# Node phase of a two-part GNN kernel: four-block groups split into early and late halves on PE, ScalarE and VectorE, with the late half's normalisation moved one step later

A Trainium2 kernel in raw Bass, reviewed for correctness before it was run.

## The reference

~~~python
import numpy as np
import jax
import jax.numpy as jnp
def _softmax(x, axis=-1):
    return jax.nn.softmax(x, axis=axis)
def _gelu(x):
    return jax.nn.gelu(x, approximate=True)
def _silu(x):
    return jax.nn.silu(x)
def _sigmoid(x):
    return jax.nn.sigmoid(x)
def _layernorm(x, axis=-1, eps=1e-05):
    m = jnp.mean(x, axis=axis, keepdims=True)
    v = jnp.var(x, axis=axis, keepdims=True)
    return (x - m) / jnp.sqrt(v + eps)
def _scatter_add(tgt, idx, src, axis=0):
    return tgt.at[idx].add(src)
def _segment_sum(src, seg, n):
    return jax.ops.segment_sum(src, seg, n)
kernel_name = 'mk_gnn_resnorm_d2_gnn_r32_285f93'
def setup_inputs(seed: int=0):
    np.random.seed(seed)
    _w = jnp.asarray
    def _rec_inputs():
        import jax
        import jax.numpy as jnp
        _gk = jax.random.key(seed)
        x = -0.0005121 + 1.001 * jax.random.normal(jax.random.fold_in(_gk, 1), (50000, 64), jnp.float32)
        src = jax.random.randint(jax.random.fold_in(_gk, 2), (50000,), 0, 50000, jnp.int32)
        dst = jax.random.randint(jax.random.fold_in(_gk, 3), (50000,), 0, 50000, jnp.int32)
        _o = jnp.argsort(dst, stable=True)
        src = src[_o]
        dst = dst[_o]
        edge_attr_64 = -9.77346e-05 + 0.999888 * jax.random.normal(jax.random.fold_in(_gk, 12), (50000, 64), jnp.float32)
        return (x, src, dst, edge_attr_64)
    x, src, dst, edge_attr_64 = _rec_inputs()
    def _L0_gnn_setup():
        import jax, jax.numpy as jnp
        import numpy as np
        N = 50000
        E = 25000
        D = 64
        L = 3
        LN_EPS = 1e-05
        def _transformer_conv(x, src, dst, edge_attr, Wq, bq, Wk, bk, Wv, bv, We, Ws, bs):
            q = x @ Wq + bq
            k = x @ Wk + bk
            v = x @ Wv + bv
            e = edge_attr @ We
            kj = k[src] + e
            alpha = jnp.sum(q[dst] * kj, axis=-1) / jnp.sqrt(jnp.float32(D))
            amax = jax.ops.segment_max(alpha, dst, num_segments=N)
            p = jnp.exp(alpha - amax[dst])
            denom = jax.ops.segment_sum(p, dst, num_segments=N)
            w = p / denom[dst]
            msg = (v[src] + e) * w[:, None]
            agg = jax.ops.segment_sum(msg, dst, num_segments=N)
            return agg + x @ Ws + bs
        def _layer_norm(x, gamma, beta):
            mu = jnp.mean(x, axis=-1, keepdims=True)
            var = jnp.mean(jnp.square(x - mu), axis=-1, keepdims=True)
            return (x - mu) * jax.lax.rsqrt(var + LN_EPS) * gamma + beta
        key = jax.random.key(seed)
        ks = jax.random.split(key, 16)
        s = 1.0 / np.sqrt(D)
        node_attr = jax.random.normal(ks[0], (N, D), dtype=jnp.float32)
        edge_attr = jax.random.normal(ks[1], (E, D), dtype=jnp.float32)
        edge_index = jax.random.randint(ks[2], (2, E), 0, N, dtype=jnp.int32)
        mk = lambda k: jax.random.normal(k, (L, D, D), dtype=jnp.float32) * s
        return {'node_attr': node_attr, 'edge_index': edge_index, 'edge_attr': edge_attr, 'Wq': mk(ks[3]), 'bq': jnp.zeros((L, D), jnp.float32), 'Wk': mk(ks[4]), 'bk': jnp.zeros((L, D), jnp.float32), 'Wv': mk(ks[5]), 'bv': jnp.zeros((L, D), jnp.float32), 'We': mk(ks[6]), 'Ws': mk(ks[7]), 'bs': jnp.zeros((L, D), jnp.float32), 'ln_gamma': jnp.ones((L - 1, D), jnp.float32), 'ln_beta': jnp.zeros((L - 1, D), jnp.float32)}
    _L0_gnn_all = _L0_gnn_setup()
    _L0_gnn_in = {k: v for k, v in _L0_gnn_all.items() if k in ('Wq', 'bq', 'Wk', 'bk', 'Wv', 'bv', 'We', 'Ws', 'bs', 'ln_gamma', 'ln_beta')}
    del _L0_gnn_all
    def _L1_gnn_setup():
        import jax, jax.numpy as jnp
        import numpy as np
        N_NODES = 50000
        N_EDGES = 25000
        DIM = 64
        N_HEADS = 4
        def _scatter_softmax(scores, dst, n_nodes):
            m = jax.ops.segment_max(scores, dst, num_segments=n_nodes)
            m = jnp.maximum(m, jnp.float32(-1000000000.0))
            ex = jnp.exp(scores - m[dst])
            denom = jax.ops.segment_sum(ex, dst, num_segments=n_nodes)
            return ex / (denom[dst] + 1e-09)
        key = jax.random.key(seed)
        ks = jax.random.split(key, 7)
        x = jax.random.normal(ks[0], (N_NODES, DIM), dtype=jnp.float32)
        Wq = jax.random.normal(ks[1], (DIM, DIM), dtype=jnp.float32) / np.sqrt(DIM)
        Wk = jax.random.normal(ks[2], (DIM, DIM), dtype=jnp.float32) / np.sqrt(DIM)
        Wv = jax.random.normal(ks[3], (DIM, DIM), dtype=jnp.float32) / np.sqrt(DIM)
        Wo = jax.random.normal(ks[4], (DIM, DIM), dtype=jnp.float32) / np.sqrt(DIM)
        src = jax.random.randint(ks[5], (N_EDGES,), 0, N_NODES, dtype=jnp.int32)
        dst = jax.random.randint(ks[6], (N_EDGES,), 0, N_NODES, dtype=jnp.int32)
        return {'x': x, 'Wq': Wq, 'Wk': Wk, 'Wv': Wv, 'Wo': Wo, 'src': src, 'dst': dst}
    _L1_gnn_all = _L1_gnn_setup()
    _L1_gnn_in = {k: v for k, v in _L1_gnn_all.items() if k in ('Wq', 'Wk', 'Wv', 'Wo')}
    del _L1_gnn_all
    return {'x': x, 'src': src, 'dst': dst, 'edge_attr_64': edge_attr_64, 'L0_gnn_Wq': _L0_gnn_in['Wq'], 'L0_gnn_bq': _L0_gnn_in['bq'], 'L0_gnn_Wk': _L0_gnn_in['Wk'], 'L0_gnn_bk': _L0_gnn_in['bk'], 'L0_gnn_Wv': _L0_gnn_in['Wv'], 'L0_gnn_bv': _L0_gnn_in['bv'], 'L0_gnn_We': _L0_gnn_in['We'], 'L0_gnn_Ws': _L0_gnn_in['Ws'], 'L0_gnn_bs': _L0_gnn_in['bs'], 'L0_gnn_ln_gamma': _L0_gnn_in['ln_gamma'], 'L0_gnn_ln_beta': _L0_gnn_in['ln_beta'], 'L1_gnn_Wq': _L1_gnn_in['Wq'], 'L1_gnn_Wk': _L1_gnn_in['Wk'], 'L1_gnn_Wv': _L1_gnn_in['Wv'], 'L1_gnn_Wo': _L1_gnn_in['Wo']}
def reference(x, src, dst, edge_attr_64, L0_gnn_Wq, L0_gnn_bq, L0_gnn_Wk, L0_gnn_bk, L0_gnn_Wv, L0_gnn_bv, L0_gnn_We, L0_gnn_Ws, L0_gnn_bs, L0_gnn_ln_gamma, L0_gnn_ln_beta, L1_gnn_Wq, L1_gnn_Wk, L1_gnn_Wv, L1_gnn_Wo):
    import jax
    import jax.numpy as jnp
    def _L0_gnn_ref(node_attr, edge_index, edge_attr, Wq, bq, Wk, bk, Wv, bv, We, Ws, bs, ln_gamma, ln_beta):
        import jax, jax.numpy as jnp
        import numpy as np
        N = 50000
        E = 25000
        D = 64
        L = 3
        LN_EPS = 1e-05
        def _transformer_conv(x, src, dst, edge_attr, Wq, bq, Wk, bk, Wv, bv, We, Ws, bs):
            q = x @ Wq + bq
            k = x @ Wk + bk
            v = x @ Wv + bv
            e = edge_attr @ We
            kj = k[src] + e
            alpha = jnp.sum(q[dst] * kj, axis=-1) / jnp.sqrt(jnp.float32(D))
            amax = jax.ops.segment_max(alpha, dst, num_segments=N)
            p = jnp.exp(alpha - amax[dst])
            denom = jax.ops.segment_sum(p, dst, num_segments=N)
            w = p / denom[dst]
            msg = (v[src] + e) * w[:, None]
            agg = jax.ops.segment_sum(msg, dst, num_segments=N)
            return agg + x @ Ws + bs
        def _layer_norm(x, gamma, beta):
            mu = jnp.mean(x, axis=-1, keepdims=True)
            var = jnp.mean(jnp.square(x - mu), axis=-1, keepdims=True)
            return (x - mu) * jax.lax.rsqrt(var + LN_EPS) * gamma + beta
        src, dst = (edge_index[0], edge_index[1])
        x = node_attr
        for i in range(L):
            x = _transformer_conv(x, src, dst, edge_attr, Wq[i], bq[i], Wk[i], bk[i], Wv[i], bv[i], We[i], Ws[i], bs[i])
            x = jax.nn.relu(x)
            if i < L - 1:
                x = _layer_norm(x, ln_gamma[i], ln_beta[i])
        return jax.nn.log_softmax(x, axis=1)
    def _L1_gnn_ref(x, Wq, Wk, Wv, Wo, src, dst):
        import jax, jax.numpy as jnp
        import numpy as np
        N_NODES = 50000
        N_EDGES = 25000
        DIM = 64
        N_HEADS = 4
        def _scatter_softmax(scores, dst, n_nodes):
            m = jax.ops.segment_max(scores, dst, num_segments=n_nodes)
            m = jnp.maximum(m, jnp.float32(-1000000000.0))
            ex = jnp.exp(scores - m[dst])
            denom = jax.ops.segment_sum(ex, dst, num_segments=n_nodes)
            return ex / (denom[dst] + 1e-09)
        N, D = x.shape
        H = N_HEADS
        Dh = D // H
        q = (x @ Wq).reshape(N, H, Dh)
        k = (x @ Wk).reshape(N, H, Dh)
        v = (x @ Wv).reshape(N, H, Dh)
        scores = jnp.einsum('ehd,ehd->eh', q[dst], k[src]) / jnp.sqrt(jnp.float32(Dh))
        alpha = _scatter_softmax(scores, dst, N)
        agg = jax.ops.segment_sum(alpha[:, :, None] * v[src], dst, num_segments=N)
        return agg.reshape(N, D) @ Wo
    edge_index = jnp.stack([src, dst])
    x = _layernorm(x + _L0_gnn_ref(x, edge_index, edge_attr_64, L0_gnn_Wq, L0_gnn_bq, L0_gnn_Wk, L0_gnn_bk, L0_gnn_Wv, L0_gnn_bv, L0_gnn_We, L0_gnn_Ws, L0_gnn_bs, L0_gnn_ln_gamma, L0_gnn_ln_beta), axis=-1)
    x = _layernorm(x + _L1_gnn_ref(x, L1_gnn_Wq, L1_gnn_Wk, L1_gnn_Wv, L1_gnn_Wo, src, dst), axis=-1)
    return x
_drawn_inputs = setup_inputs
def setup_inputs(seed=0):
    import zlib
    import numpy as np
    out = dict(_drawn_inputs(seed))
    spreads = {'L0_gnn_bq': (0.0, 0.1),
     'L0_gnn_bk': (0.0, 0.1),
     'L0_gnn_bv': (0.0, 0.1),
     'L0_gnn_bs': (0.0, 0.1),
     'L0_gnn_ln_gamma': (1.0, 0.2),
     'L0_gnn_ln_beta': (0.0, 0.1)}
    factors = {}
    for name, (base, spread) in spreads.items():
        noise = np.random.default_rng([zlib.crc32(name.encode()), seed]).standard_normal(out[name].shape)
        drawn = base * np.exp(spread * noise) if base else spread * noise
        out[name] = jnp.asarray(drawn.astype(out[name].dtype))
    for name, factor in factors.items():
        out[name] = (out[name] * factor).astype(out[name].dtype)
    return out
~~~

## The kernel before

This version passed the check below.

Parts that the change does not touch are left out, as marked.

~~~python
from contextlib import ExitStack
import concourse.bass as bass
from concourse import mybir
F32 = mybir.dt.float32
BF16 = mybir.dt.bfloat16
I32 = mybir.dt.int32
ALU = mybir.AluOpType
ACT = mybir.ActivationFunctionType
AX = mybir.AxisListType
P = 128
D = 64
C = 4
MAPC = 14
NODEC = 8
GROUP = 4
SPLIT = 112
NEVER = -1.0e30
SKIP = 1 << 20
HEADW = 16
LAYERS = (0, 1, 2, 3)
class Half:
    def __init__(self, i, par):
# ... lines 23 to 31 left out
class Signal:
    def __init__(self, sem, halves, step=1, layers=LAYERS):
        self.sem, self.halves, self.step, self.layers = sem, halves, step, layers
    def at(self, layer, k, n=None):
        before = self.halves * sum(x < layer for x in self.layers)
        return k * self.step + (before * self.step + (self.step if n is None else n))
class Landing:
    def __init__(self, sems, halves, step=16, layers=LAYERS):
        self.sem, self.halves, self.step, self.layers = sems, halves, step, layers
    def at(self, layer, i):
        before = self.halves // 2 * sum(x < layer for x in self.layers)
        return i * self.step + (before + 1) * self.step
def wait(eng, sem, value):
    if not isinstance(value, int) or value > 0:
        eng.wait_ge(sem, value)
def after(eng, signal, layer, h):
    wait(eng, signal.sem, signal.at(layer, h.k))
def landed(eng, landing, layer, h):
    wait(eng, landing.sem[h.par], landing.at(layer, h.i))
def run(eng, halves, step, lo, hi):
    start, stop = 3, (halves - 3) // 2
    for s in range(lo, 2 * start):
# ... lines 54 to 63 left out
def gnn_kernel(nc, x, src, dst, edge_attr, Wq, bq, Wk, bk, Wv, bv, We, Ws, bs, gamma, beta, Wq1, Wk1, Wv1, Wo1, out):
    N, E = x.shape[0], src.shape[0]
    COLS = -(-E // (P * 2 * C)) * 2 * C
    HALVES = COLS // C
    EP = P * COLS
    LASTC = E - (P - 1) * COLS
    FULL = LASTC // C
    MAPH = COLS // MAPC
    BLOCK = P * NODEC
    BLOCKS = -(-N // BLOCK)
    TAILP = (N - (BLOCKS - 1) * BLOCK) // NODEC
    RUN = -(-N // P)
    while N % RUN:
        RUN += 1
    NH = D // HEADW
    R = D + NH
    assert LASTC % C == 0 and LASTC > 0 and COLS % MAPC == 0 and MAPH % 2 == 0 and HALVES % 2 == 0
    assert (BLOCKS - 1) * BLOCK + TAILP * NODEC == N and E % 16 == 0
    rows = [x] + [nc.dram_tensor(f"rows{l}", (N + EP, D), F32, kind="Internal").ap() for l in (1, 2, 3)]
    acc_d = nc.dram_tensor("acc_rows", (EP, D), F32, kind="Internal").ap()
    skip_d = nc.dram_tensor("skip_rows", (EP, D), F32, kind="Internal").ap()
    x0_d = nc.dram_tensor("x_at_dst", (EP, D), F32, kind="Internal").ap()
    etail_d = nc.dram_tensor("edge_tail", ((P - SPLIT) * COLS, D), F32, kind="Internal").ap()
    dpad = nc.dram_tensor("dst_padded", (EP + 2,), I32, kind="Internal").ap()
    where_d = nc.dram_tensor("row_of_node", (N, 1), I32, kind="Internal").ap()
    def by_edge(t):
        return t.rearrange("(p j) d -> p j d", p=P)
    with ExitStack() as ctx:
        def sb(name, shape, dt=F32):
            return ctx.enter_context(nc.sbuf_tensor(name, shape, dt))
        def sem(name):
            return ctx.enter_context(nc.semaphore(name))
# ... lines 96 to 111 left out
        M = sb("M", [P, NH, COLS + 1])
        S = sb("S", [P, NH, COLS + 1])
# ... lines 114 to 132 left out
        T = sb("T", [P, 2, C, 2, D])
# ... lines 134 to 169 left out
        psT = [ctx.enter_context(nc.psum_tensor(f"psT{i}", [P, 512], F32)) for i in (0, 1)]
        psX = [ctx.enter_context(nc.psum_tensor(f"psX{i}", [P, 512], F32)) for i in (0, 1)]
        psKV = [ctx.enter_context(nc.psum_tensor(f"psKV{i}", [P, 512], F32)) for i in (0, 1)]
        psQ = [ctx.enter_context(nc.psum_tensor(f"psQ{i}", [P, 512], F32)) for i in (0, 1)]
        with ExitStack() as tmp:
            def ts(name, shape, dt=F32):
                return tmp.enter_context(nc.sbuf_tensor(name, shape, dt))
# ... lines 177 to 210 left out
            with nc.Block() as block:
                @block.sync
                def _(sp):
# ... lines 214 to 229 left out
                    for part in range(3):
                        for c in range(C):
                            for l in range(3):
                                sp.dma_start(bias3[part:part + 1, l, :, c, :],
                                             bsplit[0:1, part, l, :].rearrange("o (t d) -> o t d", t=2)).then_inc(bias_in, 16)
                    sp.wait_ge(bias_in, 16 * 9 * C)
                @block.gpsimd
# ... lines 237 to 320 left out
        with ExitStack() as tmp:
            def ts(name, shape, dt=F32):
                return tmp.enter_context(nc.sbuf_tensor(name, shape, dt))
# ... lines 324 to 341 left out
            GROUPS = BLOCKS // GROUP
            assert BLOCKS % GROUP == 1
            psA, psB = psT + psX, psQ + psKV
            class NodeSignal:
                def __init__(self, name, steps):
                    self.sem, self.steps = sem(name), steps
                def at(self, group, t, blk):
                    if isinstance(group, int) and group == GROUPS:
                        return GROUPS * GROUP * self.steps + t + 1
                    return group * (GROUP * self.steps) + (GROUP * t + blk + 1)
                def wait(self, eng, group, t, blk):
                    wait(eng, self.sem, self.at(group, t, blk))
            n_tr, n_ev, n_mm, n_relu = (NodeSignal(s, 3) for s in ("n_tr", "n_ev", "n_mm", "n_relu"))
            n_val = NodeSignal("n_val", 4)
            n_cen, n_sq, n_var, n_lv, n_rstd = (NodeSignal(s, 4) for s in ("n_cen", "n_sq", "n_var", "n_lv", "n_rstd"))
            n_z, n_ez, n_es, n_ln = (NodeSignal(s, 1) for s in ("n_z", "n_ez", "n_es", "n_ln"))
            n_link = sem("n_link")
            nld = [sem(f"nld_{b}") for b in range(GROUP)]
            nst = [[sem(f"nst{t}_{b}") for b in range(GROUP)] for t in range(4)]
            map_in = [sem("map_in_a"), sem("map_in_b")]
            map_done = [sem("map_done_a"), sem("map_done_b")]
            map_kept = [sem("map_kept_a"), sem("map_kept_b")]
            pool_step = sem("pool_step")
            def block_rows(t, group, blk):
                if isinstance(group, int) and group == GROUPS:
                    return t[GROUPS * GROUP * BLOCK:N, :].rearrange("(p c) d -> p c d", c=NODEC)
                v = t[0:GROUPS * GROUP * BLOCK, :].rearrange("(b p c) d -> b p (c d)", p=P, c=NODEC)
                return v[bass.ds(GROUP * group + blk, 1), :, :].rearrange("b p (c d) -> (b p) c d", c=NODEC)
            def parts(group):
                return TAILP if isinstance(group, int) and group == GROUPS else P
            def blocks(group):
                return range(1 if isinstance(group, int) and group == GROUPS else GROUP)
            def over_groups(eng, body):
                body(0)
                with eng.Fori(1, GROUPS - 1) as i:
                    body(i)
                body(GROUPS - 1)
                body(GROUPS)
            with nc.Block() as block:
                @block.sync
                def _(sp):
                    W1 = MAPH // 2
                    for phase in (0, 1):
                        def ring(i, par):
                            cols = bass.ds((2 * i + par) * MAPC, MAPC)
                            wait(sp, map_done[par], (i + phase * W1) * (16 * MAPC))
                            if phase == 0:
                                sp.dma_start(mapidx[:, par, :], end_i[:, cols]).then_inc(map_in[par], 16)
                                sp.dma_start(mapval[:, par, :], pos_i[:, cols]).then_inc(map_in[par], 16)
                                return
                            if not (isinstance(i, int) and i == 0):
                                sp.dma_start(row_i[:, bass.ds((2 * i + par - 2) * MAPC, MAPC)],
                                             mapval[:, par, :]).then_inc(map_kept[par], 16)
                                wait(sp, map_kept[par], i * 16)
                            sp.dma_start(mapidx[:, par, :], src_i[:, cols]).then_inc(map_in[par], 16)
                        for par in (0, 1):
# ... lines 398 to 429 left out
                def _(pe):
                    def turn(i, t, b):
                        if t == 0:
                            pe.wait_ge(nld[b], i * 16 + 16)
                        else:
                            n_val.wait(pe, i, t - 1, b)
                        source = nx[:, b] if t == 0 else nval[:, b, t - 1]
                        for g in range(NODEC // 2):
                            ins = nc.tensor.transpose(psA[b][:, g * P:(g + 1) * P],
                                                      source[:, 2 * g:2 * g + 2, :].rearrange("p c d -> p (c d)"), ident[:, :])
                        ins.then_inc(n_tr.sem, 1)
                    def skip_term(i, t, b):
                        n_ev.wait(pe, i, t, b)
                        for g in range(NODEC // C):
                            nc.tensor.matmul(psB[b][:, g * C * D:(g + 1) * C * D], ones3[:, :], bias3[:, t, 1, :, D:2 * D],
                                             start=(g == 0), stop=False)
                        for g in range(NODEC // 2):
                            ins = nc.tensor.matmul(psB[b][:, g * P:(g + 1) * P], nT[:, b, g * P:(g + 1) * P],
                                                   wqs[:, t, :, D:2 * D], start=False, stop=(g == NODEC // 2 - 1))
                        ins.then_inc(n_mm.sem, 1)
                    def body(i):
                        for t in range(3):
                            for b in blocks(i):
                                turn(i, t, b)
                                if b > 0:
                                    skip_term(i, t, b - 1)
                            skip_term(i, t, b)
                    over_groups(pe, body)
                @block.scalar
                def _(act):
                    act.preload_act_table_set("natural_log_exp_and_others")
                    def load(i, b):
                        act.dma_start(nx[0:parts(i), b, :, :], block_rows(x, i, b)).then_inc(nld[b], 16)
                    def store(i, t):
                        for b in blocks(i):
                            n_val.wait(act, i, t, b)
                            act.dma_start(block_rows(out if t == 3 else rows[t + 1], i, b),
                                          nval[0:parts(i), b, t, :, :]).then_inc(nst[t][b], 16)
                    def relu(i, t, b):
                        n_mm.wait(act, i, t, b)
                        nc.scalar.activation(na[:, b], psB[b][:, :].rearrange("p (c d) -> p c d", d=D), ACT.Relu).then_inc(n_relu.sem, 1)
                    def body(i):
                        for t in range(4):
                            if t < 3:
                                for b in blocks(i):
                                    n_tr.wait(act, i, t, b)
                                    nc.scalar.copy(nT[:, b, :], psA[b][:, :]).then_inc(n_ev.sem, 1)
                                    if b > 0:
                                        relu(i, t, b - 1)
                                relu(i, t, b)
                            if t > 0:
                                store(i, t - 1)
                            elif not isinstance(i, int) or i > 0:
                                store(i - 1, 3)
                            if t == 2:
                                for b in blocks(i):
                                    n_z.wait(act, i, 0, b)
                                    nc.scalar.activation(nb[:, b], na[:, b], ACT.Exp).then_inc(n_ez.sem, 1)
                                for b in blocks(i):
                                    n_es.wait(act, i, 0, b)
                                    nc.scalar.activation(nsmall[:, b, 0, :], nsmall[:, b, 1, :], ACT.Ln).then_inc(n_ln.sem, 1)
                            for b in blocks(i):
                                n_cen.wait(act, i, t, b)
                                if t == 2 and not (isinstance(i, int) and (i == GROUPS or i == GROUPS - 1 and b > 0)):
                                    load(i + 1, b)
                                nc.scalar.activation(nsq[:, b], ncen[:, b], ACT.Square).then_inc(n_sq.sem, 1)
                            for b in blocks(i):
                                n_var.wait(act, i, t, b)
                                nc.scalar.activation(nlnv[:, b, :], nvar[:, b, :], ACT.Ln, bias=eps[:, 0:1], scale=1.0 / D).then_inc(n_lv.sem, 1)
                            for b in blocks(i):
                                n_lv.wait(act, i, t, b)
                                nc.scalar.activation(nrstd[:, b, :], nlnv[:, b, :], ACT.Exp, scale=-0.5).then_inc(n_rstd.sem, 1)
                    for b in range(GROUP):
                        load(0, b)
                    over_groups(act, body)
                    store(GROUPS, 3)
                    for t in range(4):
                        for b in range(GROUP):
                            act.wait_ge(nst[t][b], 16 * (GROUPS + (b == 0)))
                @block.vector
                def _(dve):
                    LINKS = 11
                    tt, tsc = nc.vector.tensor_tensor, nc.vector.tensor_scalar
                    def body(i):
                        n = [0]
                        first = i * (GROUP * LINKS)
                        def count(ins):
                            n[0] += 1
                            ins.then_inc(n_link, 1)
                            return n[0]
                        def need(step):
                            dve.wait_ge(n_link, first + step)
                        def wide(small):
                            return small.unsqueeze(2).broadcast_to([P, NODEC, D])
                        for t in range(4):
                            h = [na[:, b] if t < 3 else nval[:, b, 2] for b in blocks(i)]
                            if t == 2:
                                maxima = []
                                for b in blocks(i):
                                    n_relu.wait(dve, i, t, b)
                                    maxima.append(count(nc.vector.reduce_max(nsmall[:, b, 0, :], h[b], AX.X)))
                                for b in blocks(i):
                                    need(maxima[b])
                                    tt(h[b], h[b], wide(nsmall[:, b, 0, :]), ALU.subtract).then_inc(n_z.sem, 1)
                                for b in blocks(i):
                                    n_ez.wait(dve, i, 0, b)
                                    nc.vector.reduce_sum(nsmall[:, b, 1, :], nb[:, b], AX.X).then_inc(n_es.sem, 1)
                                logs = []
                                for b in blocks(i):
                                    n_ln.wait(dve, i, 0, b)
                                    logs.append(count(tt(nb[:, b], h[b], wide(nsmall[:, b, 0, :]), ALU.subtract)))
                                last = []
                                for b in blocks(i):
                                    need(logs[b])
                                    last.append(count(tt(na[:, b], nb[:, b], nx[:, b], ALU.add)))
                            sums, means = [], []
                            for b in blocks(i):
                                if t < 2:
                                    n_relu.wait(dve, i, t, b)
                                elif t == 2:
                                    need(last[b])
                                else:
                                    n_val.wait(dve, i, 2, b)
                                sums.append(count(nc.vector.reduce_sum(nsmall[:, b, 0, :], h[b], AX.X)))
                                if b > 0:
                                    need(sums[b - 1])
                                    means.append(count(tsc(nsmall[:, b - 1, 1, :], nsmall[:, b - 1, 0, :], 1.0 / D, None, ALU.mult)))
                            need(sums[-1])
                            means.append(count(tsc(nsmall[:, b, 1, :], nsmall[:, b, 0, :], 1.0 / D, None, ALU.mult)))
                            for b in blocks(i):
                                need(means[b])
                                tt(ncen[:, b], h[b], wide(nsmall[:, b, 1, :]), ALU.subtract).then_inc(n_cen.sem, 1)
                            for b in blocks(i):
                                n_sq.wait(dve, i, t, b)
                                nc.vector.reduce_sum(nvar[:, b, :], nsq[:, b], AX.X).then_inc(n_var.sem, 1)
                            for b in blocks(i):
                                n_rstd.wait(dve, i, t, b)
                                wait(dve, nst[t][b], i * 16)
                                tt(nval[:, b, t], ncen[:, b], wide(nrstd[:, b, :]), ALU.mult).then_inc(n_val.sem, 1)
                        assert n[0] == len(blocks(i)) * LINKS
                    over_groups(dve, body)
        chain = {}
        lead_x, xs_ready = signal("lead_x", (1, 2, 3)), signal("xs_ready", (1, 2, 3))
        gathered, gathered_x = landing("gathered", step=16 * C), landing("gathered_x", (0,), 16 * C)
        edges_in, x0_in = landing("edges_in", (0, 1, 2), 32), landing("x0_in", (2,))
        acc_out, skip_out, rows_out = landing("acc_out"), landing("skip_out", (0, 1, 2)), landing("rows_out", (0, 1, 2))
        x0_out, out_done = landing("x0_out", (0,)), landing("out_done", (3,), 16 * C)
        idx_ready, transposed, fT_ready = signal("idx_ready"), signal("transposed"), signal("fT_ready")
        xT_ready, kv_ready, q_ready, qs_ready = signal("xT_ready", (0, 1, 2)), signal("kv_ready"), signal("q_ready"), signal("qs_ready")
        prod_done, alpha_done, floor_done = signal("prod_done"), signal("alpha_done"), signal("floor_done", (3,))
        max_done, dif0_done, dif_ready, exp_ready = (signal(s) for s in ("max_done", "dif0_done", "dif_ready", "exp_ready"))
        sum_done, pv_done, seps_done, sinv_done = signal("sum_done"), signal("pv_done"), signal("seps_done"), signal("sinv_done")
        carried, acc_step = signal("carried", (3,), C), signal("acc_step", step=C)
        norm_done, added, relu_done = signal("norm_done"), signal("added"), signal("relu_done", (0, 1, 2))
        agT_made, agT_ready, wo_ready = signal("agT_made", (3,)), signal("agT_ready", (3,)), signal("wo_ready", (3,))
        hmax_done, z_ready, ez_ready, esum_ready = (signal(s, (2,)) for s in ("hmax_done", "z_ready", "ez_ready", "esum_ready"))
        ln_ready, lsm_done, res_done = (signal(s, (2,)) for s in ("ln_ready", "lsm_done", "res_done"))
        res_ready = signal("res_ready", (3,))
        fsum_done = signal("fsum_done", (2, 3))
        mean_done, cen_ready, rmask_done = (signal(s) for s in ("mean_done", "cen_ready", "rmask_done"))
        square_done, lnv_done, rstd_ready, value_ready = (signal(s) for s in ("square_done", "lnv_done", "rstd_ready", "value_ready"))
# ... lines 591 to 609 left out
        for l in LAYERS:
            H = NH if l == 3 else 1
            F = D // H
            RL = D + H
            SCALE = float(F) ** -0.5
            lag = 3
            G = 2 * D if l < 3 else D
# ... lines 617 to 620 left out
            def split(t):
                return t.rearrange("p c (h f) -> p c h f", h=H)
            def wide(small):
                return small.unsqueeze(2).broadcast_to([P, C, D])
            def link_from(eng, semaphore, start):
                n = [start]
                def link(ins):
                    n[0] += 1
                    ins.then_inc(semaphore, 1)
                    eng.wait_ge(semaphore, n[0])
                return link, n
            with nc.Block() as block:
                @block.sync
                def _(sp):
                    def load(h):
                        after(sp, transposed, l, h.plus(-2))
                        for lo, hi, t in ((0, SPLIT, edge_attr[0:SPLIT * COLS, :]), (SPLIT, P, etail_d)):
# ... lines 638 to 645 left out
                    def store_skip(h):
                        after(sp, qs_ready, l, h)
                        sp.dma_start(by_edge(skip_d)[:, h.cols(), :], qs[:, h.par, :, D:2 * D]).then_inc(skip_out.sem[h.par], 16)
                    def store(h):
                        after(sp, acc_step, l, h)
                        sp.dma_start(by_edge(acc_d)[:, h.cols(), :], acc[:, h.par * C:(h.par + 1) * C, :]).then_inc(acc_out.sem[h.par], 16)
# ... lines 652 to 819 left out
                def _(act):
                    def evacuate(h):
# ... lines 822 to 824 left out
                        after(act, q_ready, l, h.plus(-2))
                        nc.scalar.copy(fT[:, p, :], psT[p][:, :]).then_inc(fT_ready.sem, 1)
                        if l < 3:
                            nc.scalar.copy(xT[:, p, :], psX[p][:, 0:2 * P]).then_inc(xT_ready.sem, 1)
                    def indices(h):
                        p = h.par
                        landed(act, gathered, l, h.plus(-2))
                        if l == 0:
                            landed(act, gathered_x, l, h.plus(-2))
                            nc.scalar.copy(idxr[:, p, 1, :], dst_i[:, h.cols()])
                        nc.scalar.copy(idxr[:, p, 0, :], (src_i if l == 0 else row_i)[:, h.cols()]).then_inc(idx_ready.sem, 1)
                    def queries(h):
                        p = h.par
                        after(act, q_ready, l, h)
                        after(act, added if l < 3 else prod_done, l, h.plus(-2))
                        if l < 3:
                            landed(act, skip_out, l, h.plus(-2))
                        nc.scalar.copy(qs[:, p, :, 0:G], psQ[p][:, 0:C * G].rearrange("p (c d) -> p c d", c=C)).then_inc(qs_ready.sem, 1)
                    def relu(h):
                        after(act, added, l, h)
                        after(act, cen_ready, l, h.plus(-2))
# ... lines 846 to 848 left out
                    def residual(h):
                        after(act, xs_ready, l, h)
                        after(act, added, l, h.plus(-2))
                        nc.scalar.copy(x0[:, h.par, :, :], xs[:, h.par, :, :]).then_inc(res_ready.sem, 1)
                    def variance(h):
                        p = h.par
# ... lines 855 to 859 left out
                        after(act, square_done, l, h)
                        nc.scalar.activation(lnv[:, :], var[:, p, :], ACT.Ln, bias=eps[:, 0:1], scale=1.0 / D).then_inc(lnv_done.sem, 1)
                        after(act, lnv_done, l, h)
                        nc.scalar.activation(rstd[:, p, :], lnv[:, :], ACT.Exp, scale=-0.5).then_inc(rstd_ready.sem, 1)
                    def exponentials(h):
                        p = h.par
                        after(act, dif_ready, l, h)
                        after(act, acc_step, l, h.plus(-2))
                        nc.scalar.activation(ex[:, p, :, 0:H * C], dif[:, p, :, 0:H * C], ACT.Exp, scale=SCALE).then_inc(exp_ready.sem, 1)
                    def aggregate(h):
                        after(act, agT_made, l, h)
                        after(act, wo_ready, l, h.plus(-1))
                        nc.scalar.copy(agT[:, :], psX[0][:, 0:2 * P]).then_inc(agT_ready.sem, 1)
                    def softmax_exp(h):
                        after(act, z_ready, l, h)
                        nc.scalar.activation(ez[:, :, :], t1[:, :, :], ACT.Exp).then_inc(ez_ready.sem, 1)
                    def logarithm(h):
                        after(act, esum_ready, l, h)
                        nc.scalar.activation(lns[:, :], esum[:, :], ACT.Ln).then_inc(ln_ready.sem, 1)
                    def step(h):
                        stage(queries, h, 0, HALVES)
# ... lines 881 to 898 left out
                    link(nc.scalar.activation(ctile["e1"][0:RL, :], ctile["d1"][0:RL, :], ACT.Exp, scale=SCALE))
                    nc.scalar.activation(ctile["e2"][0:RL, :], ctile["d2"][0:RL, :], ACT.Exp, scale=SCALE).then_inc(w_exp.sem, 1)
                    act.wait_ge(m_ready.sem, at(m_ready, l))
                    link(nc.scalar.activation(ctile["e1"][0:RL, :], ctile["d1"][0:RL, :], ACT.Exp, scale=SCALE))
                    nc.scalar.activation(ctile["e2"][0:RL, :], ctile["d2"][0:RL, :], ACT.Exp, scale=SCALE).then_inc(m_exp.sem, 1)
                    if l == 2:
                        act.wait_ge(f_z.sem, at(f_z, l))
                        nc.scalar.activation(fc[:, :], fa[:, :], ACT.Exp).then_inc(f_ez.sem, 1)
                        act.wait_ge(f_es.sem, at(f_es, l))
                        nc.scalar.activation(fsm[:, 1:2], fsm[:, 0:1], ACT.Ln).then_inc(f_ln.sem, 1)
                    act.wait_ge(f_cen.sem, at(f_cen, l))
                    nc.scalar.activation(fc[:, :], fcen[:, :], ACT.Square, accum_out=fsm[:, 4:5]).then_inc(f_sq.sem, 1)
                    act.wait_ge(f_sq.sem, at(f_sq, l))
                    nc.scalar.activation(fsm[:, 5:6], fsm[:, 4:5], ACT.Ln, bias=eps[:, 0:1], scale=1.0 / D).then_inc(f_lv.sem, 1)
                    act.wait_ge(f_lv.sem, at(f_lv, l))
                    nc.scalar.activation(fsm[:, 6:7], fsm[:, 5:6], ACT.Exp, scale=-0.5).then_inc(f_rstd.sem, 1)
                    chain["act"] = n[0]
                @block.vector
                def _(dve):
# ... lines 918 to 920 left out
                    def lead_part(h):
                        after(dve, xs_ready, l, h.plus(-1))
                        tt(leadx[:, :, :], wide(lead[:, h.cols()]), fix[:, :].unsqueeze(1).broadcast_to([P, C, D]), ALU.mult).then_inc(lead_x.sem, 1)
                    def inputs(h):
                        after(dve, transposed, l, h.plus(-2))
# ... lines 926 to 933 left out
                    def scores(h):
                        after(dve, prod_done, l, h)
                        nc.vector.reduce_sum(heads(alpha[:, h.par, :]).rearrange("p h c -> p c h"), split(prod[:, :, :]), AX.X).then_inc(alpha_done.sem, 1)
                    def maxima(h):
                        j, am = h.k * C, heads(alpha[:, h.par, :])
                        after(dve, alpha_done, l, h)
                        if l == 3:
                            am = heads(alphac[:, :])
                            tsc(am, heads(alpha[:, h.par, :]), -1.0e9 / SCALE, None, ALU.max).then_inc(floor_done.sem, 1)
                            after(dve, floor_done, l, h)
                        for hd in range(H):
# ... lines 945 to 952 left out
                    def exponents(h):
# ... lines 954 to 956 left out
                        tt(heads(dif[:, p, 0, :]), heads(dif0[:, :]), m, ALU.subtract)
                        tt(heads(dif[:, p, 1, :]), heads(alpha[:, p, :]), m, ALU.subtract).then_inc(dif_ready.sem, 1)
                    def totals(h):
                        p, j = h.par, h.k * C
# ... lines 961 to 970 left out
                    def accumulate(c):
                        def piece(h):
                            p, decay = h.par, heads(ex[:, h.par, 0, :])
                            before = acc[:, (p * C + c - 1) % (2 * C), :]
                            if c == 0:
                                after(dve, pv_done, l, h)
                                landed(dve, acc_out, l, h.plus(-2))
                            wait(dve, acc_step.sem, acc_step.at(l, h.k, c))
                            if l < 3:
                                ins = nc.vector.scalar_tensor_tensor(acc[:, p * C + c, :], before, decay[:, 0, c:c + 1], pv[:, c, :],
                                                                     ALU.mult, ALU.add)
                            else:
                                tt(carry[:, :].rearrange("p (h f) -> p h f", h=H), before.rearrange("p (h f) -> p h f", h=H),
                                   decay[:, :, c:c + 1].broadcast_to([P, H, F]), ALU.mult).then_inc(carried.sem, 1)
                                wait(dve, carried.sem, carried.at(l, h.k, c + 1))
                                ins = tt(acc[:, p * C + c, :], carry[:, :], pv[:, c, :], ALU.add)
                            ins.then_inc(acc_step.sem, 1)
                        return piece
                    acc0, acc1, acc2, acc3 = (accumulate(c) for c in range(C))
                    def divisors(h):
                        after(dve, sum_done, l, h)
                        after(dve, sinv_done, l, h.plus(-1))
                        tsc(heads(stot[:, :]), S[:, 0:H, bass.ds(h.k * C + 1, C)], 1.0e-9 if l == 3 else 0.0, None, ALU.add).then_inc(seps_done.sem, 1)
                    def inverses(h):
                        after(dve, norm_done, l, h.plus(-1))
# ... lines 996 to 1006 left out
                    def skip_added(h):
# ... lines 1008 to 1011 left out
                        else:
                            after(dve, wo_ready, l, h)
                            after(dve, res_ready, l, h)
                            tt(t3[:, :, :], psX[1][:, 0:C * D].rearrange("p (c d) -> p c d", c=C), x0[:, h.par, :, :], ALU.add).then_inc(added.sem, 1)
                    def relu(h):
                        after(dve, z_ready, l, h.plus(-1))
                        after(dve, added, l, h)
                        tsc(yout[:, 0], t2[:, :, :], 0.0, None, ALU.max).then_inc(relu_done.sem, 1)
                    def row_maxima(h):
                        after(dve, relu_done, l, h)
                        nc.vector.reduce_max(hmax[:, :], yout[:, 0], AX.X).then_inc(hmax_done.sem, 1)
                    def less_maximum(h):
                        after(dve, hmax_done, l, h)
                        tt(t1[:, :, :], yout[:, 0], wide(hmax[:, :]), ALU.subtract).then_inc(z_ready.sem, 1)
                    def exp_sum(h):
                        after(dve, ez_ready, l, h)
                        nc.vector.reduce_sum(esum[:, :], ez[:, :, :], AX.X).then_inc(esum_ready.sem, 1)
                    def less_log(h):
                        after(dve, ln_ready, l, h)
                        after(dve, res_done, l, h.plus(-1))
                        tt(yout[:, 1], t1[:, :, :], wide(lns[:, :]), ALU.subtract).then_inc(lsm_done.sem, 1)
                    def x0_added(h):
                        after(dve, cen_ready, l, h.plus(-1))
# ... lines 1035 to 1037 left out
                    def row_sums(h):
                        after(dve, res_done if l == 2 else added, l, h)
                        nc.vector.reduce_sum(csum[:, h.par, :], t3[:, :, :], AX.X).then_inc(fsum_done.sem, 1)
                    def means(h):
                        after(dve, fsum_done if l > 1 else relu_done, l, h)
                        tsc(mean[:, :], csum[:, h.par, :], 1.0 / D, None, ALU.mult).then_inc(mean_done.sem, 1)
                    def centred(h):
                        after(dve, mean_done, l, h)
                        after(dve, value_ready, l, h.plus(-2))
                        tt(cen[:, h.par, :, :], t3[:, :, :] if l > 1 else yout[:, h.par], wide(mean[:, :]), ALU.subtract).then_inc(cen_ready.sem, 1)
                    def row_scales(h):
                        after(dve, rstd_ready, l, h)
                        after(dve, value_ready, l, h.plus(-1))
                        tt(rmask[:, :], rstd[:, h.par, :], ownlast[:, h.cols()], ALU.mult).then_inc(rmask_done.sem, 1)
                    def values(h):
# ... lines 1053 to 1057 left out
                        target = feats[:, h.cols(), :] if l < 3 else yout[:, p, :, :]
                        tt(target, cen[:, p, :, :], wide(rmask[:, :]), ALU.mult).then_inc(value_ready.sem, 1)
                    pieces = [(weighted, -1), (qk_product, 0), (totals, -1), (acc0, -1), (scores, 0), (acc1, -1)]
                    if l == 2:
# ... lines 1062 to 1091 left out
                    link(nc.vector.memset(rx[:, :, :], 0.0))
                    nc.vector.reduce_sum(rf[:, D:RL], big[:, 0:H, :], AX.X).then_inc(fix_preset.sem, 1)
                    dve.wait_ge(fix_preset.sem, at(fix_preset, l))
                    link(nc.vector.tensor_copy(ra[:, 0:D], acc[:, 2 * C - 1, :]))
# ... lines 1096 to 1163 left out
_INS = ["x", "src", "dst", "edge_attr_64", "L0_gnn_Wq", "L0_gnn_bq", "L0_gnn_Wk", "L0_gnn_bk", "L0_gnn_Wv", "L0_gnn_bv",
        "L0_gnn_We", "L0_gnn_Ws", "L0_gnn_bs", "L0_gnn_ln_gamma", "L0_gnn_ln_beta", "L1_gnn_Wq", "L1_gnn_Wk", "L1_gnn_Wv",
        "L1_gnn_Wo"]
def kernel(**inputs):
# ... lines 1168 to 1172 left out
    for name in _INS:
        a = np.ascontiguousarray(inputs[name])
        arrays[f"in_{name}"] = a
        args.append(nc.dram_tensor(f"in_{name}", a.shape, mybir.dt.from_np(a.dtype), kind="ExternalInput").ap())
    out = nc.dram_tensor("out_0", inputs["x"].shape, F32, kind="ExternalOutput").ap()
# ... lines 1178 to 1180 left out
~~~

## The change

The node phase handles groups of four 1024-row blocks, and each engine used to finish one step for all four before starting the next. The new schedule splits each group into blocks 0–1 and blocks 2–3 and runs the late half's square, variance, scale and store during the following step. One half's latency-bound chain then overlaps the other half's work. The late half's step 3 carries over into the next group's step 0, so `body(1)` is taken out of the loop as well.

~~~diff
--- before.py
+++ after.py
@@ -370,11 +370,22 @@
             def parts(group):
                 return TAILP if isinstance(group, int) and group == GROUPS else P
             def blocks(group):
                 return range(1 if isinstance(group, int) and group == GROUPS else GROUP)
+            def early(group):
+                return blocks(group)[:GROUP // 2]
+            def late(group):
+                return blocks(group)[GROUP // 2:]
+            def late_before(i, t):
+                if t > 0:
+                    return i, t - 1, late(i)
+                if isinstance(i, int) and i == 0:
+                    return 0, 3, ()
+                return i + (-1), 3, late(GROUPS - 1)
             def over_groups(eng, body):
                 body(0)
-                with eng.Fori(1, GROUPS - 1) as i:
+                body(1)
+                with eng.Fori(2, GROUPS - 1) as i:
                     body(i)
                 body(GROUPS - 1)
                 body(GROUPS)
             with nc.Block() as block:
@@ -448,62 +459,79 @@
                                                    wqs[:, t, :, D:2 * D], start=False, stop=(g == NODEC // 2 - 1))
                         ins.then_inc(n_mm.sem, 1)
                     def body(i):
                         for t in range(3):
-                            for b in blocks(i):
-                                turn(i, t, b)
-                                if b > 0:
-                                    skip_term(i, t, b - 1)
-                            skip_term(i, t, b)
+                            for part in (early(i), late(i)):
+                                for b in part:
+                                    turn(i, t, b)
+                                for b in part:
+                                    skip_term(i, t, b)
                     over_groups(pe, body)
                 @block.scalar
                 def _(act):
                     act.preload_act_table_set("natural_log_exp_and_others")
                     def load(i, b):
                         act.dma_start(nx[0:parts(i), b, :, :], block_rows(x, i, b)).then_inc(nld[b], 16)
-                    def store(i, t):
-                        for b in blocks(i):
+                    def store(i, t, part):
+                        for b in part:
                             n_val.wait(act, i, t, b)
                             act.dma_start(block_rows(out if t == 3 else rows[t + 1], i, b),
                                           nval[0:parts(i), b, t, :, :]).then_inc(nst[t][b], 16)
-                    def relu(i, t, b):
-                        n_mm.wait(act, i, t, b)
-                        nc.scalar.activation(na[:, b], psB[b][:, :].rearrange("p (c d) -> p c d", d=D), ACT.Relu).then_inc(n_relu.sem, 1)
+                    def turned(i, t, part):
+                        for b in part:
+                            n_tr.wait(act, i, t, b)
+                            nc.scalar.copy(nT[:, b, :], psA[b][:, :]).then_inc(n_ev.sem, 1)
+                    def relu(i, t, part):
+                        for b in part:
+                            n_mm.wait(act, i, t, b)
+                            nc.scalar.activation(na[:, b], psB[b][:, :].rearrange("p (c d) -> p c d", d=D), ACT.Relu).then_inc(n_relu.sem, 1)
+                    def softmax(i, part):
+                        for b in part:
+                            n_z.wait(act, i, 0, b)
+                            nc.scalar.activation(nb[:, b], na[:, b], ACT.Exp).then_inc(n_ez.sem, 1)
+                        for b in part:
+                            n_es.wait(act, i, 0, b)
+                            nc.scalar.activation(nsmall[:, b, 0, :], nsmall[:, b, 1, :], ACT.Ln).then_inc(n_ln.sem, 1)
+                    def squares(i, t, part):
+                        for b in part:
+                            n_cen.wait(act, i, t, b)
+                            if t == 2 and not (isinstance(i, int) and (i == GROUPS or i == GROUPS - 1 and b > 0)):
+                                load(i + 1, b)
+                            nc.scalar.activation(nsq[:, b], ncen[:, b], ACT.Square).then_inc(n_sq.sem, 1)
+                    def scales(i, t, part):
+                        for b in part:
+                            n_var.wait(act, i, t, b)
+                            nc.scalar.activation(nlnv[:, b, :], nvar[:, b, :], ACT.Ln, bias=eps[:, 0:1], scale=1.0 / D).then_inc(n_lv.sem, 1)
+                        for b in part:
+                            n_lv.wait(act, i, t, b)
+                            nc.scalar.activation(nrstd[:, b, :], nlnv[:, b, :], ACT.Exp, scale=-0.5).then_inc(n_rstd.sem, 1)
                     def body(i):
                         for t in range(4):
+                            A, B, before = early(i), late(i), late_before(i, t)
                             if t < 3:
-                                for b in blocks(i):
-                                    n_tr.wait(act, i, t, b)
-                                    nc.scalar.copy(nT[:, b, :], psA[b][:, :]).then_inc(n_ev.sem, 1)
-                                    if b > 0:
-                                        relu(i, t, b - 1)
-                                relu(i, t, b)
+                                turned(i, t, A)
+                                relu(i, t, A)
                             if t > 0:
-                                store(i, t - 1)
+                                store(i, t - 1, A)
                             elif not isinstance(i, int) or i > 0:
-                                store(i - 1, 3)
+                                store(i + (-1), 3, early(GROUPS - 1))
+                            squares(*before)
                             if t == 2:
-                                for b in blocks(i):
-                                    n_z.wait(act, i, 0, b)
-                                    nc.scalar.activation(nb[:, b], na[:, b], ACT.Exp).then_inc(n_ez.sem, 1)
-                                for b in blocks(i):
-                                    n_es.wait(act, i, 0, b)
-                                    nc.scalar.activation(nsmall[:, b, 0, :], nsmall[:, b, 1, :], ACT.Ln).then_inc(n_ln.sem, 1)
-                            for b in blocks(i):
-                                n_cen.wait(act, i, t, b)
-                                if t == 2 and not (isinstance(i, int) and (i == GROUPS or i == GROUPS - 1 and b > 0)):
-                                    load(i + 1, b)
-                                nc.scalar.activation(nsq[:, b], ncen[:, b], ACT.Square).then_inc(n_sq.sem, 1)
-                            for b in blocks(i):
-                                n_var.wait(act, i, t, b)
-                                nc.scalar.activation(nlnv[:, b, :], nvar[:, b, :], ACT.Ln, bias=eps[:, 0:1], scale=1.0 / D).then_inc(n_lv.sem, 1)
-                            for b in blocks(i):
-                                n_lv.wait(act, i, t, b)
-                                nc.scalar.activation(nrstd[:, b, :], nlnv[:, b, :], ACT.Exp, scale=-0.5).then_inc(n_rstd.sem, 1)
+                                softmax(i, A)
+                            squares(i, t, A)
+                            scales(*before)
+                            if t < 3:
+                                turned(i, t, B)
+                            scales(i, t, A)
+                            if t < 3:
+                                relu(i, t, B)
+                            store(*before)
+                            if t == 2:
+                                softmax(i, B)
                     for b in range(GROUP):
                         load(0, b)
                     over_groups(act, body)
-                    store(GROUPS, 3)
+                    store(GROUPS, 3, early(GROUPS))
                     for t in range(4):
                         for b in range(GROUP):
                             act.wait_ge(nst[t][b], 16 * (GROUPS + (b == 0)))
                 @block.vector
@@ -520,53 +548,57 @@
                         def need(step):
                             dve.wait_ge(n_link, first + step)
                         def wide(small):
                             return small.unsqueeze(2).broadcast_to([P, NODEC, D])
-                        for t in range(4):
-                            h = [na[:, b] if t < 3 else nval[:, b, 2] for b in blocks(i)]
-                            if t == 2:
-                                maxima = []
-                                for b in blocks(i):
-                                    n_relu.wait(dve, i, t, b)
-                                    maxima.append(count(nc.vector.reduce_max(nsmall[:, b, 0, :], h[b], AX.X)))
-                                for b in blocks(i):
-                                    need(maxima[b])
-                                    tt(h[b], h[b], wide(nsmall[:, b, 0, :]), ALU.subtract).then_inc(n_z.sem, 1)
-                                for b in blocks(i):
-                                    n_ez.wait(dve, i, 0, b)
-                                    nc.vector.reduce_sum(nsmall[:, b, 1, :], nb[:, b], AX.X).then_inc(n_es.sem, 1)
-                                logs = []
-                                for b in blocks(i):
-                                    n_ln.wait(dve, i, 0, b)
-                                    logs.append(count(tt(nb[:, b], h[b], wide(nsmall[:, b, 0, :]), ALU.subtract)))
-                                last = []
-                                for b in blocks(i):
-                                    need(logs[b])
-                                    last.append(count(tt(na[:, b], nb[:, b], nx[:, b], ALU.add)))
-                            sums, means = [], []
-                            for b in blocks(i):
+                        def log_softmax(part):
+                            maxima, logs, sums = {}, {}, {}
+                            for b in part:
+                                n_relu.wait(dve, i, 2, b)
+                                maxima[b] = count(nc.vector.reduce_max(nsmall[:, b, 0, :], na[:, b], AX.X))
+                            for b in part:
+                                need(maxima[b])
+                                tt(na[:, b], na[:, b], wide(nsmall[:, b, 0, :]), ALU.subtract).then_inc(n_z.sem, 1)
+                            for b in part:
+                                n_ez.wait(dve, i, 0, b)
+                                nc.vector.reduce_sum(nsmall[:, b, 1, :], nb[:, b], AX.X).then_inc(n_es.sem, 1)
+                            for b in part:
+                                n_ln.wait(dve, i, 0, b)
+                                logs[b] = count(tt(nb[:, b], na[:, b], wide(nsmall[:, b, 0, :]), ALU.subtract))
+                            for b in part:
+                                need(logs[b])
+                                sums[b] = count(tt(na[:, b], nb[:, b], nx[:, b], ALU.add))
+                            return sums
+                        def centre(t, part):
+                            ready = log_softmax(part) if t == 2 else None
+                            h = {b: na[:, b] if t < 3 else nval[:, b, 2] for b in part}
+                            sums, means = {}, {}
+                            for b in part:
                                 if t < 2:
                                     n_relu.wait(dve, i, t, b)
                                 elif t == 2:
-                                    need(last[b])
+                                    need(ready[b])
                                 else:
                                     n_val.wait(dve, i, 2, b)
-                                sums.append(count(nc.vector.reduce_sum(nsmall[:, b, 0, :], h[b], AX.X)))
-                                if b > 0:
-                                    need(sums[b - 1])
-                                    means.append(count(tsc(nsmall[:, b - 1, 1, :], nsmall[:, b - 1, 0, :], 1.0 / D, None, ALU.mult)))
-                            need(sums[-1])
-                            means.append(count(tsc(nsmall[:, b, 1, :], nsmall[:, b, 0, :], 1.0 / D, None, ALU.mult)))
-                            for b in blocks(i):
+                                sums[b] = count(nc.vector.reduce_sum(nsmall[:, b, 0, :], h[b], AX.X))
+                            for b in part:
+                                need(sums[b])
+                                means[b] = count(tsc(nsmall[:, b, 1, :], nsmall[:, b, 0, :], 1.0 / D, None, ALU.mult))
+                            for b in part:
                                 need(means[b])
                                 tt(ncen[:, b], h[b], wide(nsmall[:, b, 1, :]), ALU.subtract).then_inc(n_cen.sem, 1)
-                            for b in blocks(i):
-                                n_sq.wait(dve, i, t, b)
+                        def normalise(group, t, part):
+                            for b in part:
+                                n_sq.wait(dve, group, t, b)
                                 nc.vector.reduce_sum(nvar[:, b, :], nsq[:, b], AX.X).then_inc(n_var.sem, 1)
-                            for b in blocks(i):
-                                n_rstd.wait(dve, i, t, b)
-                                wait(dve, nst[t][b], i * 16)
+                            for b in part:
+                                n_rstd.wait(dve, group, t, b)
+                                wait(dve, nst[t][b], group * 16)
                                 tt(nval[:, b, t], ncen[:, b], wide(nrstd[:, b, :]), ALU.mult).then_inc(n_val.sem, 1)
+                        for t in range(4):
+                            centre(t, early(i))
+                            normalise(*late_before(i, t))
+                            normalise(i, t, early(i))
+                            centre(t, late(i))
                         assert n[0] == len(blocks(i)) * LINKS
                     over_groups(dve, body)
         chain = {}
         lead_x, xs_ready = signal("lead_x", (1, 2, 3)), signal("xs_ready", (1, 2, 3))
~~~

## The check

The check is the build for the chip, then a run in the instruction-level simulator with its race detector on. The run must end, and the outputs must be finite and agree with the reference within bounds. The ways it can end:

A. it passes
B. a data race: two accesses to the same memory (SBUF, PSUM or DRAM) that nothing orders, a PSUM bank conflict among them
C. a semaphore race: a wait that different increments can meet, or an increment or clear that is not ordered with a wait and can change what the wait sees
D. deadlock or hang: instructions wait on each other for ever, whether the build finds the cycle, the simulator stops, or the run times out
E. NaN or inf turns up in an output or on the way
F. wrong values: finite, but they differ from the reference by more than the check allows
G. a read of memory that was never written or still holds another tile's data, or an access out of bounds
H. the build refuses the kernel: no space, an operand or instruction that the hardware rules do not allow, or a check of the builder such as low-precision accumulation
I. the chip stops the program with an error

## The review, before the run

Sizes: N = 50000 gives BLOCKS = 49, GROUPS = 12 and TAILP = 106. The groups run as 0, 1, the loop over 2..10, then 11 and 12. Group 12 has one block, so `early` is [0] and `late` is empty.

**Semaphore order.** `NodeSignal.at` assumes increments in (group, t, block) order.
- `n_tr`, `n_ev`, `n_mm`, `n_relu` and `n_cen` go early then late within each t.
- `n_sq`, `n_var`, `n_lv`, `n_rstd` and `n_val` go (t-1, late), then (t, early). This is the same order.
- At the seam, `at(11,3,3)` = 176+12+3+1 = 192 and `at(12,0,0)` = 193.
- `n_z`, `n_ez`, `n_es` and `n_ln` go early then late, and reach 49 at the tail.
- `n_link` counts 2+2+5+2 = 11 per block. `normalise` adds none, so the carried-over work does not disturb `first = i * (GROUP * LINKS)`.

**Deadlock.** In step t, ScalarE runs `turned`/`relu` for A, then `squares(*before)`, `squares(i, t, A)` and `scales(*before)`. It then runs `turned(i, t, B)`, `scales(i, t, A)` and `relu(i, t, B)`.
- VectorE runs `centre(t, A)`, `normalise(t-1, B)`, `normalise(t, A)`, `centre(t, B)`.
- `scales(*before)` needs `n_var(t-1,B)`, which needs the already issued `n_sq(t-1,B)`. The resulting `n_val(t-1,B)` releases PE `turn(t,B)` and then `turned(i, t, B)`.
- At t = 2, `softmax(i, B)` comes after `scales(i, t, A)`, so VectorE can leave `normalise(2, A)` and reach `log_softmax(B)`.
- At t = 3, `centre(3, B)` waits for `n_val(i,2,B)`, which VectorE produced earlier in that step.
- No wait points at work later in its own engine's order.

**Buffers.**
- `nx[b]`: reloaded in `squares` with argument t == 2, after `n_cen(i,2,b)`. That follows both the PE transpose and the `na = nb + nx` add. Late blocks reload during step 3. Group 11 reloads only block 0.
- `na[b]`: `relu(i, t, B)` comes after `squares(*before)` has waited for `n_cen(t-1,B)`. A waited in the previous step.
- `nsmall`: its next reduction comes after `normalise` of the same block, whose `n_sq` wait follows the last read. ScalarE's Ln over slot 0 follows `n_z` and `n_es`.
- `ncen`, `nsq`, `nvar`, `nrstd`: each rewrite follows the matching `n_sq`, `n_var`, `n_rstd` or `n_val` wait. From step 3 to the next group's step 0, `ncen` relies on VectorE order plus later links, as the passing version did.
- `nval[b,t]`: `wait(dve, nst[t][b], group * 16)` uses the carried-over group number, not the current one. The matching store was issued a group earlier, so each `nst` has one transfer in flight.
- PSUM: `psA[b]` and `psB[b]` are separate full banks. Reuse follows `n_val` or `nld`, both downstream of ScalarE's read.

**Ends.** Group 0 step 0 gets an empty carry. Body 12 step 0 stores early and late of group 11 at t = 3, and `store(GROUPS, 3, early(GROUPS))` closes the tail. The final waits are 16·13 for block 0 and 16·12 for the others, matching the stores issued. The tail's empty late list adds no increments, and the assertion sees 11.

**Same-engine reads after writes.** Every statistic still has `need(...)`, `n_val.wait` or `n_lv.wait` before use. The Trainium skill's VectorE page says the drain alone does not make these safe, so they matter; none was dropped.

**Numerics and space.** Formulas, dtypes and tensors are unchanged. Stale rows in the partial tail are finite and are not stored.

The least trusted place is the loop-carried group `i + (-1)`, which feeds semaphore values and `bass.ds`. Over 2..10 it gives 1..9, so slices stay in range. The old loop already used `i - 1` in `store`. Peeling body 1 makes the zero-valued `nst` wait an integer, which `wait` skips.

Chances: A 90, B 3, C 1, D 2, E 0.5, F 1, G 0.5, H 1.5, I 0.5.

Forecast: A

## The result

The version passed the check.

## Which parts matter

Each of these was run through the same check:

- the change without its part at lines 524 to 569 (from `for t in range(4):`) of the kernel before: deadlocked ("DeadlockException: Deadlock detected! / simulate(): machine quiescent with 64 timeline(s) still parked — deadlock: /   core 0 I-1162: parked on SemWait { wait: SyncWait { sync_type: semaphore, id: 117, ant_name: Some("n_cen"), wait_mode: sem_ge_imm, wait_value: Some(1), wait_reg: None }, receive_overhead_ns: 8 }")

## Why

**The engines' orders fit together, and a run shows that they must.** In step 0 of `body(0)` ScalarE runs `turned(i, t, A)`, `relu(i, t, A)` and an empty `squares(*before)`. It then reaches `squares(i, t, A)`, whose first wait is `n_cen.wait(act, i, t, b)` with value 0 + (4·0 + 0 + 1) = 1. `relu(i, t, B)` comes later in ScalarE's code.

With the old VectorE body kept, the summing loop passes blocks 0 and 1. It then stops at `n_relu.wait(dve, i, t, b)` for block 2, value 3. The first `n_cen` increment comes only after that loop.

So ScalarE waits for `n_cen` ≥ 1 from VectorE. VectorE waits for `n_relu` ≥ 3, which ScalarE would raise only after `squares`. The run without the VectorE part deadlocked, and the message names `n_cen` with `wait_value: Some(1)`. The new `centre(t, early(i))` touches only blocks 0 and 1, so two relus are enough.

**The carried half.** VectorE ends step t with `centre(t, late(i))`. In step t+1 ScalarE runs `squares(*before)` before `scales(*before)`, and VectorE's `normalise(*late_before(i, t))` takes its sums between them and multiplies after `scales(*before)`. The store is split for the same reason: `store(i, t - 1, A)` stands before `squares(*before)`, and `store(*before)` stands after `scales(*before)`. Storing all four blocks at the first place would make ScalarE wait for a late `n_val` that needs its own later `n_sq` (not run).

**Counter order.** `NodeSignal.at` assumes increments in (group, t, block) order. VectorE normalises the carried half before the current early half, and ScalarE orders squares and scales the same way. If either engine swapped the pair, waits could be met by the wrong block's increments (not run).

**The group number of the carry.** `wait(dve, nst[t][b], group * 16)` uses the carried group. In `body(1)`, step 0, `group` is 0 and no wait is emitted. With `i * 16` it would ask for 16 on `nst[3][2]`. The first store there waits for the `n_val` that this instruction raises, so it would deadlock (not run).

**The tail.** Group 12 has one block. Its step 0 still has to finish group 11, so the code uses `early(GROUPS - 1)` and `late(GROUPS - 1)`. With `early(i)` there, block 1 of group 11 would not be stored at step 3, and the closing wait on `nst[3][1]` for 16·12 would never be met (not run).

**Buffer reuse.**
- `relu(i, t, B)` rewrites `na` after `squares(*before)` has waited for the late half's previous `n_cen`.
- `nx` is reloaded only in `squares` with `t == 2`, after `n_cen` for that block. By then `na = nb + nx` is done.
- `nT[:, b]` is rewritten after `relu` has waited for that block's `n_mm`.
- Each block keeps its own `psA[b]` and `psB[b]`, each [P, 512] in fp32. The Trainium skill's page "PSUM — Partial Sum Buffer" gives that size as one bank.

**Links.** `centre` and `log_softmax` keep 11 counted instructions per block, and `normalise` counts none. So `first = i * (GROUP * LINKS)` still matches.

**Not settled.** No run tests whether peeling `body(1)` is needed. None leaves out the PE part or the ScalarE part alone. No figure shows that the overlap saves time.

## On a chip

The pass does not show that the new interleaving is faster on a chip; no timing is printed. The Trainium skill's "VectorE: DVE Perf Modes" page says that a same-engine read after write needs a semaphore or similar, and in the code the new `centre` and `log_softmax` keep their `need(...)` waits. The rewrite of `ncen` in the next group's step 0 rests on VectorE's instruction order together with the `need(...)` waits on later instructions that come before it, and no chip run is shown for it.

## The review in hindsight

The forecast was right. The deciding step was the deadlock trace, which wrote out both engines' orders inside one step: "VectorE runs `centre(t, A)`, `normalise(t-1, B)`, `normalise(t, A)`, `centre(t, B)`." It then followed `n_sq`, `n_var` and `n_val` between them. That is the property the run with the VectorE part left out turned on: an order that splits the group on ScalarE but not on VectorE stops at the first `n_cen` wait.

The count of increments in (group, t, block) order, and the seam value 192 followed by 193, closed the other main risk. The point about the carried-over group number in the `nst` wait was also well placed.

The review put least trust in `i + (-1)`; the passing run executes it, and no run above isolates it. The pairing of the ScalarE and VectorE orders is needed, as the deadlocked run shows. The summary "No wait points at work later in its own engine's order" is correct. It would have been firmer with the first step of `body(0)` counted out: two relus issued, `n_cen` ≥ 1 wanted next.

## What to carry to other kernels

When a batch is split into halves on several engines, check the split on all of them together. An engine that asks for a result after half the batch, before it hands over the other half, deadlocks against one that still wants the whole batch first, as the run without the VectorE part did. Write out the first step with real semaphore values, and place each wait and its increment in both engines' code order. Check that VectorE reads of its own fresh results still have their semaphore waits after such a reordering.
